# Edge-ordering phase: storing the gathered source rows to DRAM from the sync queue while they are normalised in place

A Trainium2 kernel in raw Bass, reviewed for correctness before it was run.

## The reference

~~~python
import numpy as np
import jax
import jax.numpy as jnp
def _softmax(x, axis=-1):
    return jax.nn.softmax(x, axis=axis)
def _gelu(x):
    return jax.nn.gelu(x, approximate=True)
def _silu(x):
    return jax.nn.silu(x)
def _sigmoid(x):
    return jax.nn.sigmoid(x)
def _layernorm(x, axis=-1, eps=1e-05):
    m = jnp.mean(x, axis=axis, keepdims=True)
    v = jnp.var(x, axis=axis, keepdims=True)
    return (x - m) / jnp.sqrt(v + eps)
def _scatter_add(tgt, idx, src, axis=0):
    return tgt.at[idx].add(src)
def _segment_sum(src, seg, n):
    return jax.ops.segment_sum(src, seg, n)
kernel_name = 'mk_gnn_preln_d4_gnn_r64_6c6e98'
def setup_inputs(seed: int=0):
    np.random.seed(seed)
    _w = jnp.asarray
    def _rec_inputs():
        import jax
        import jax.numpy as jnp
        _gk = jax.random.key(seed)
        x = -0.0005121 + 1.001 * jax.random.normal(jax.random.fold_in(_gk, 1), (100000, 32), jnp.float32)
        src = jax.random.randint(jax.random.fold_in(_gk, 2), (50000,), 0, 100000, jnp.int32)
        dst = jax.random.randint(jax.random.fold_in(_gk, 3), (50000,), 0, 100000, jnp.int32)
        _o = jnp.argsort(dst, stable=True)
        src = src[_o]
        dst = dst[_o]
        edge_attr_3 = jax.random.uniform(jax.random.fold_in(_gk, 11), (50000, 3), jnp.float32, 0.0, 1)
        edge_attr_8 = -0.00010739 + 0.99994 * jax.random.normal(jax.random.fold_in(_gk, 12), (50000, 8), jnp.float32)
        return (x, src, dst, edge_attr_3, edge_attr_8)
    x, src, dst, edge_attr_3, edge_attr_8 = _rec_inputs()
    def _L0_gnn_setup():
        import jax, jax.numpy as jnp
        import numpy as np
        N_NODES = 100000
        N_EDGES = 25000
        D = 32
        H = 2 * D
        EPS = 1e-07
        def _edge_softmax(logits, dst, num_nodes):
            m = jax.ops.segment_max(logits, dst, num_segments=num_nodes)
            e = jnp.exp(logits - m[dst])
            s = jax.ops.segment_sum(e, dst, num_segments=num_nodes)
            return e / s[dst]
        key = jax.random.key(seed)
        ks = jax.random.split(key, 6)
        x = jax.random.normal(ks[0], (N_NODES, D), dtype=jnp.float32)
        edge_index = jax.random.randint(ks[1], (2, N_EDGES), 0, N_NODES, dtype=jnp.int64)
        beta = jnp.ones((1,), dtype=jnp.float32)
        W1 = jax.random.normal(ks[2], (D, H), dtype=jnp.float32) * (1.0 / np.sqrt(D))
        b1 = jnp.zeros((H,), dtype=jnp.float32)
        W2 = jax.random.normal(ks[3], (H, D), dtype=jnp.float32) * (1.0 / np.sqrt(H))
        b2 = jnp.zeros((D,), dtype=jnp.float32)
        return {'x': x, 'edge_index': edge_index, 'beta': beta, 'W1': W1, 'b1': b1, 'W2': W2, 'b2': b2}
    _L0_gnn_all = _L0_gnn_setup()
    _L0_gnn_in = {k: v for k, v in _L0_gnn_all.items() if k in ('beta', 'W1', 'b1', 'W2', 'b2')}
    del _L0_gnn_all
    def _L1_gnn_setup():
        import jax, jax.numpy as jnp
        import numpy as np
        N_NODES = 50000
        N_EDGES = 12500
        C_IN = 32
        C_OUT = 32
        BN_EPS = 1e-05
        def batch_norm(h, gamma, beta):
            mean = jnp.mean(h, axis=0)
            var = jnp.mean((h - mean) ** 2, axis=0)
            return (h - mean) * jax.lax.rsqrt(var + BN_EPS) * gamma + beta
        key = jax.random.key(seed)
        ks = jax.random.split(key, 8)
        x = jax.random.normal(ks[0], (N_NODES, C_IN), dtype=jnp.float32)
        edge_index = jax.random.randint(ks[1], (2, N_EDGES), 0, N_NODES, dtype=jnp.int64)
        s1 = 1.0 / np.sqrt(2 * C_IN)
        s2 = 1.0 / np.sqrt(C_OUT)
        W1 = jax.random.uniform(ks[2], (2 * C_IN, C_OUT), jnp.float32, -s1, s1)
        b1 = jax.random.uniform(ks[3], (C_OUT,), jnp.float32, -s1, s1)
        W2 = jax.random.uniform(ks[4], (C_OUT, C_OUT), jnp.float32, -s2, s2)
        b2 = jax.random.uniform(ks[5], (C_OUT,), jnp.float32, -s2, s2)
        gamma1 = jnp.ones((C_OUT,), jnp.float32)
        beta1 = jnp.zeros((C_OUT,), jnp.float32)
        gamma2 = jnp.ones((C_OUT,), jnp.float32)
        beta2 = jnp.zeros((C_OUT,), jnp.float32)
        return {'x': x, 'W1': W1, 'b1': b1, 'gamma1': gamma1, 'beta1': beta1, 'W2': W2, 'b2': b2, 'gamma2': gamma2, 'beta2': beta2, 'edge_index': edge_index}
    _L1_gnn_all = _L1_gnn_setup()
    _L1_gnn_in = {k: v for k, v in _L1_gnn_all.items() if k in ('W1', 'b1', 'gamma1', 'beta1', 'W2', 'b2', 'gamma2', 'beta2')}
    del _L1_gnn_all
    def _L2_gnn_setup():
        import jax, jax.numpy as jnp
        import numpy as np
        DIM = 3
        K = 3
        S = 2 ** DIM
        KTOT = K ** DIM
        N_NODES = 100000
        N_EDGES = 25000
        C_IN = 32
        C_OUT = 32
        _BITS = np.array([[s >> d & 1 for d in range(DIM)] for s in range(S)], dtype=np.int32)
        _STRIDES = np.array([K ** d for d in range(DIM)], dtype=np.int32)
        def spline_basis(edge_attr):
            pos = edge_attr * (K - 1)
            lo = jnp.floor(pos)
            frac = pos - lo
            lo = lo.astype(jnp.int32)
            bits = jnp.asarray(_BITS)
            bits_f = bits.astype(edge_attr.dtype)
            basis = jnp.prod(bits_f[None] * frac[:, None, :] + (1.0 - bits_f[None]) * (1.0 - frac[:, None, :]), axis=-1)
            idx = jnp.clip(lo[:, None, :] + bits[None], 0, K - 1)
            wi = jnp.sum(idx * jnp.asarray(_STRIDES), axis=-1)
            return (basis, wi)
        def spline_conv(x, edge_index, basis, wi, weight, root, bias):
            n = x.shape[0]
            src, dst = (edge_index[0], edge_index[1])
            xW = jnp.einsum('ni,kio->nko', x, weight)
            msg = jnp.zeros((src.shape[0], weight.shape[2]), dtype=x.dtype)
            for s in range(S):
                msg = msg + basis[:, s, None] * xW[src, wi[:, s]]
            out = jax.ops.segment_sum(msg, dst, num_segments=n)
            deg = jax.ops.segment_sum(jnp.ones((dst.shape[0],), dtype=x.dtype), dst, num_segments=n)
            out = out / jnp.clip(deg, 1.0)[:, None]
            return out + x @ root + bias
        key = jax.random.key(seed)
        ks = jax.random.split(key, 10)
        x = jax.random.normal(ks[0], (N_NODES, C_IN), dtype=jnp.float32)
        edge_index = jax.random.randint(ks[1], (2, N_EDGES), 0, N_NODES, dtype=jnp.int32)
        edge_attr = jax.random.uniform(ks[2], (N_EDGES, DIM), dtype=jnp.float32)
        scale = 0.1
        w1 = jax.random.normal(ks[3], (KTOT, C_IN, C_OUT), dtype=jnp.float32) * scale
        root1 = jax.random.normal(ks[4], (C_IN, C_OUT), dtype=jnp.float32) * scale
        b1 = jnp.zeros((C_OUT,), dtype=jnp.float32)
        w2 = jax.random.normal(ks[5], (KTOT, C_OUT, C_OUT), dtype=jnp.float32) * scale
        root2 = jax.random.normal(ks[6], (C_OUT, C_OUT), dtype=jnp.float32) * scale
        b2 = jnp.zeros((C_OUT,), dtype=jnp.float32)
        return {'x': x, 'edge_index': edge_index, 'edge_attr': edge_attr, 'w1': w1, 'root1': root1, 'b1': b1, 'w2': w2, 'root2': root2, 'b2': b2}
    _L2_gnn_all = _L2_gnn_setup()
    _L2_gnn_in = {k: v for k, v in _L2_gnn_all.items() if k in ('w1', 'root1', 'b1', 'w2', 'root2', 'b2')}
    del _L2_gnn_all
    def _L3_gnn_setup():
        import jax, jax.numpy as jnp
        import numpy as np
        N_NODES = 100000
        N_EDGES = 25000
        NODE_DIM = 32
        EDGE_DIM = 8
        NUM_LAYERS = 3
        NEG_SLOPE = 0.01
        EPS = 0.0
        key = jax.random.key(seed)
        ks = jax.random.split(key, 7)
        x = jax.random.normal(ks[0], (N_NODES, NODE_DIM), dtype=jnp.float32)
        edge_attr = jax.random.normal(ks[1], (N_EDGES, EDGE_DIM), dtype=jnp.float32)
        W = jax.random.normal(ks[2], (NUM_LAYERS, NODE_DIM, NODE_DIM), dtype=jnp.float32) / np.sqrt(NODE_DIM)
        b = jax.random.normal(ks[3], (NUM_LAYERS, NODE_DIM), dtype=jnp.float32) * 0.01
        We = jax.random.normal(ks[4], (NUM_LAYERS, EDGE_DIM, NODE_DIM), dtype=jnp.float32) / np.sqrt(EDGE_DIM)
        be = jax.random.normal(ks[5], (NUM_LAYERS, NODE_DIM), dtype=jnp.float32) * 0.01
        edge_index = jax.random.randint(ks[6], (2, N_EDGES), 0, N_NODES, dtype=jnp.int64 if jax.config.jax_enable_x64 else jnp.int32)
        return {'x': x, 'edge_attr': edge_attr, 'W': W, 'b': b, 'We': We, 'be': be, 'edge_index': edge_index}
    _L3_gnn_all = _L3_gnn_setup()
    _L3_gnn_in = {k: v for k, v in _L3_gnn_all.items() if k in ('W', 'b', 'We', 'be')}
    del _L3_gnn_all
    return {'x': x, 'src': src, 'dst': dst, 'edge_attr_3': edge_attr_3, 'edge_attr_8': edge_attr_8, 'L0_gnn_beta': _L0_gnn_in['beta'], 'L0_gnn_W1': _L0_gnn_in['W1'], 'L0_gnn_b1': _L0_gnn_in['b1'], 'L0_gnn_W2': _L0_gnn_in['W2'], 'L0_gnn_b2': _L0_gnn_in['b2'], 'L1_gnn_W1': _L1_gnn_in['W1'], 'L1_gnn_b1': _L1_gnn_in['b1'], 'L1_gnn_gamma1': _L1_gnn_in['gamma1'], 'L1_gnn_beta1': _L1_gnn_in['beta1'], 'L1_gnn_W2': _L1_gnn_in['W2'], 'L1_gnn_b2': _L1_gnn_in['b2'], 'L1_gnn_gamma2': _L1_gnn_in['gamma2'], 'L1_gnn_beta2': _L1_gnn_in['beta2'], 'L2_gnn_w1': _L2_gnn_in['w1'], 'L2_gnn_root1': _L2_gnn_in['root1'], 'L2_gnn_b1': _L2_gnn_in['b1'], 'L2_gnn_w2': _L2_gnn_in['w2'], 'L2_gnn_root2': _L2_gnn_in['root2'], 'L2_gnn_b2': _L2_gnn_in['b2'], 'L3_gnn_W': _L3_gnn_in['W'], 'L3_gnn_b': _L3_gnn_in['b'], 'L3_gnn_We': _L3_gnn_in['We'], 'L3_gnn_be': _L3_gnn_in['be']}
def reference(x, src, dst, edge_attr_3, edge_attr_8, L0_gnn_beta, L0_gnn_W1, L0_gnn_b1, L0_gnn_W2, L0_gnn_b2, L1_gnn_W1, L1_gnn_b1, L1_gnn_gamma1, L1_gnn_beta1, L1_gnn_W2, L1_gnn_b2, L1_gnn_gamma2, L1_gnn_beta2, L2_gnn_w1, L2_gnn_root1, L2_gnn_b1, L2_gnn_w2, L2_gnn_root2, L2_gnn_b2, L3_gnn_W, L3_gnn_b, L3_gnn_We, L3_gnn_be):
    import jax
    import jax.numpy as jnp
    def _L0_gnn_ref(x, edge_index, beta, W1, b1, W2, b2):
        import jax, jax.numpy as jnp
        import numpy as np
        N_NODES = 100000
        N_EDGES = 25000
        D = 32
        H = 2 * D
        EPS = 1e-07
        def _edge_softmax(logits, dst, num_nodes):
            m = jax.ops.segment_max(logits, dst, num_segments=num_nodes)
            e = jnp.exp(logits - m[dst])
            s = jax.ops.segment_sum(e, dst, num_segments=num_nodes)
            return e / s[dst]
        n = x.shape[0]
        dst = edge_index[0]
        src = edge_index[1]
        edge_msg = jax.nn.relu(x[src]) + EPS
        alpha = _edge_softmax(beta * edge_msg, dst, n)
        h = jax.ops.segment_sum(edge_msg * alpha, dst, num_segments=n)
        h = jax.nn.relu(h @ W1 + b1) @ W2 + b2
        return h
    def _L1_gnn_ref(x, W1, b1, gamma1, beta1, W2, b2, gamma2, beta2, edge_index):
        import jax, jax.numpy as jnp
        import numpy as np
        N_NODES = 50000
        N_EDGES = 12500
        C_IN = 32
        C_OUT = 32
        BN_EPS = 1e-05
        def batch_norm(h, gamma, beta):
            mean = jnp.mean(h, axis=0)
            var = jnp.mean((h - mean) ** 2, axis=0)
            return (h - mean) * jax.lax.rsqrt(var + BN_EPS) * gamma + beta
        row, col = (edge_index[0], edge_index[1])
        ef = jnp.concatenate([x[row], x[col]], axis=-1)
        h = jax.nn.relu(batch_norm(ef @ W1 + b1, gamma1, beta1))
        h = jax.nn.relu(batch_norm(h @ W2 + b2, gamma2, beta2))
        out = jax.ops.segment_sum(h, row, num_segments=x.shape[0])
        return out
    def _L2_gnn_ref(x, edge_index, edge_attr, w1, root1, b1, w2, root2, b2):
        import jax, jax.numpy as jnp
        import numpy as np
        DIM = 3
        K = 3
        S = 2 ** DIM
        KTOT = K ** DIM
        N_NODES = 100000
        N_EDGES = 25000
        C_IN = 32
        C_OUT = 32
        _BITS = np.array([[s >> d & 1 for d in range(DIM)] for s in range(S)], dtype=np.int32)
        _STRIDES = np.array([K ** d for d in range(DIM)], dtype=np.int32)
        def spline_basis(edge_attr):
            pos = edge_attr * (K - 1)
            lo = jnp.floor(pos)
            frac = pos - lo
            lo = lo.astype(jnp.int32)
            bits = jnp.asarray(_BITS)
            bits_f = bits.astype(edge_attr.dtype)
            basis = jnp.prod(bits_f[None] * frac[:, None, :] + (1.0 - bits_f[None]) * (1.0 - frac[:, None, :]), axis=-1)
            idx = jnp.clip(lo[:, None, :] + bits[None], 0, K - 1)
            wi = jnp.sum(idx * jnp.asarray(_STRIDES), axis=-1)
            return (basis, wi)
        def spline_conv(x, edge_index, basis, wi, weight, root, bias):
            n = x.shape[0]
            src, dst = (edge_index[0], edge_index[1])
            xW = jnp.einsum('ni,kio->nko', x, weight)
            msg = jnp.zeros((src.shape[0], weight.shape[2]), dtype=x.dtype)
            for s in range(S):
                msg = msg + basis[:, s, None] * xW[src, wi[:, s]]
            out = jax.ops.segment_sum(msg, dst, num_segments=n)
            deg = jax.ops.segment_sum(jnp.ones((dst.shape[0],), dtype=x.dtype), dst, num_segments=n)
            out = out / jnp.clip(deg, 1.0)[:, None]
            return out + x @ root + bias
        basis, wi = spline_basis(edge_attr)
        h = jax.nn.elu(spline_conv(x, edge_index, basis, wi, w1, root1, b1))
        h = jax.nn.elu(spline_conv(h, edge_index, basis, wi, w2, root2, b2))
        return h
    def _L3_gnn_ref(x, edge_attr, W, b, We, be, edge_index):
        import jax, jax.numpy as jnp
        import numpy as np
        N_NODES = 100000
        N_EDGES = 25000
        NODE_DIM = 32
        EDGE_DIM = 8
        NUM_LAYERS = 3
        NEG_SLOPE = 0.01
        EPS = 0.0
        src = edge_index[0]
        dst = edge_index[1]
        n = x.shape[0]
        for l in range(NUM_LAYERS):
            e = edge_attr @ We[l] + be[l]
            msg = jax.nn.relu(x[src] + e)
            agg = jax.ops.segment_sum(msg, dst, num_segments=n)
            h = (1.0 + EPS) * x + agg
            x = jax.nn.leaky_relu(h @ W[l] + b[l], negative_slope=NEG_SLOPE)
        return x
    edge_index = jnp.stack([src, dst])
    h = jnp.maximum(_layernorm(x, axis=-1), 0.0)
    x = x + _L0_gnn_ref(h, edge_index, L0_gnn_beta, L0_gnn_W1, L0_gnn_b1, L0_gnn_W2, L0_gnn_b2)
    h = jnp.maximum(_layernorm(x, axis=-1), 0.0)
    x = x + _L1_gnn_ref(h, L1_gnn_W1, L1_gnn_b1, L1_gnn_gamma1, L1_gnn_beta1, L1_gnn_W2, L1_gnn_b2, L1_gnn_gamma2, L1_gnn_beta2, edge_index)
    h = jnp.maximum(_layernorm(x, axis=-1), 0.0)
    x = x + _L2_gnn_ref(h, edge_index, edge_attr_3, L2_gnn_w1, L2_gnn_root1, L2_gnn_b1, L2_gnn_w2, L2_gnn_root2, L2_gnn_b2)
    h = jnp.maximum(_layernorm(x, axis=-1), 0.0)
    x = x + _L3_gnn_ref(h, edge_attr_8, L3_gnn_W, L3_gnn_b, L3_gnn_We, L3_gnn_be, edge_index)
    return x
_drawn_inputs = setup_inputs
def setup_inputs(seed=0):
    import zlib
    import numpy as np
    out = dict(_drawn_inputs(seed))
    spreads = {'L0_gnn_b1': (0.0, 0.1),
     'L0_gnn_b2': (0.0, 0.1),
     'L1_gnn_gamma1': (1.0, 0.2),
     'L1_gnn_beta1': (0.0, 0.1),
     'L1_gnn_gamma2': (1.0, 0.2),
     'L1_gnn_beta2': (0.0, 0.1),
     'L2_gnn_b1': (0.0, 0.479),
     'L2_gnn_b2': (0.0, 0.1)}
    factors = {'L1_gnn_b1': 8.0, 'L1_gnn_b2': 8.0, 'L3_gnn_b': 8.0, 'L3_gnn_be': 8.0}
    for name, (base, spread) in spreads.items():
        noise = np.random.default_rng([zlib.crc32(name.encode()), seed]).standard_normal(out[name].shape)
        drawn = base * np.exp(spread * noise) if base else spread * noise
        out[name] = jnp.asarray(drawn.astype(out[name].dtype))
    for name, factor in factors.items():
        out[name] = (out[name] * factor).astype(out[name].dtype)
    return out
~~~

## The kernel before

This version failed with a semaphore race:

~~~text
SemaphoreRace: DVE (I-5706) waits for semaphore $133 sort_akept0 >= 16, which can be met by SP (I-421) (incremented it to 16) and also by SP (I-517) (incremented it to 208): on hardware the wait may pass after either.
~~~

Parts that the change does not touch are left out, as marked.

~~~python
from contextlib import ExitStack
import concourse.bass as bass
from concourse import mybir
F32 = mybir.dt.float32
I32 = mybir.dt.int32
ALU = mybir.AluOpType
ACT = mybir.ActivationFunctionType
AX = mybir.AxisListType
P = 128
D = 32
CH = 8
BIG = 1.0e30
FAR = 8388608.0
class Names:
    pass
class Link:
    def __init__(self, eng, sem):
        self.eng, self.sem, self.base, self.n = eng, sem, 0, 0
    def at(self, base):
        self.base, self.n = base, 0
    def inc(self, ins):
        self.n += 1
# ... lines 23 to 57 left out
class Phase:
# ... lines 59 to 69 left out
    def sb(self, n, s, d=F32):
        return self.ctx.enter_context(self.nc.sbuf_tensor(f"{self.name}_{n}", s, d))
    def sb2(self, n, s, d=F32):
        return [self.sb(f"{n}{i}", s, d) for i in range(2)]
    def ps(self, n, s=(P, 512), d=F32):
        return self.ctx.enter_context(self.nc.psum_tensor(f"{self.name}_{n}", list(s), d))
    def sem(self, n):
        self.sems.append(self.nc.alloc_semaphore(name=f"{self.name}_{n}"))
# ... lines 78 to 170 left out
SR, SF = 98, 512
FAKE = 100000
TOP = 3.0e38
G2, Q4 = 2, SF // P
GQ = G2 * Q4
# ... lines 176 to 317 left out
class Join:
# ... lines 319 to 354 left out
        act.wait_ge(self.turned, 4)
        act.copy(n.XW[1][:, :, :], n.psW[:, :, :]).then_inc(self.keep, 1)
    def forward(self, v, link, key, slot):
        n, g = self.net, self.g
        X, XW, C, CW = n.X, n.XW, n.C, n.CW
        flat2 = lambda t: flat_of(t[:, :, :])
        link.inc(v.memset(X[0][:, 0, :], 300000.0))
        link.inc(v.memset(X[0][:, 1, :], -1.0))
        link.inc(v.memset(flat2(XW[0]), 0.0))
        v.wait_ge(link.sem, link.base + link.n)
        link.inc(v.tensor_scalar(X[0][0:SR, 0, :], key[:, 0, :], 2.0, None, ALU.mult))
        link.inc(v.tensor_scalar(X[0][0:SR, 1, :], key[:, 1, :], 2.0, 1.0, ALU.mult, ALU.add))
        link.inc(v.tensor_scalar(XW[0][0:SR, 0, :], slot[:, :], 1.0, None, ALU.add))
        link.inc(v.tensor_scalar(XW[0][0:SR, 1, :], slot[:, :], -1.0, -1.0, ALU.mult, ALU.add))
        v.wait_ge(link.sem, link.base + link.n)
        pair = lambda t: (t[:, 0, :], t[:, 1, :])
        n.exchange_with(v, link, pair(X[0]), pair(X[1]), pair(XW[0]), pair(XW[1]), self.past[0], n.gap[:, 0:SF])
        v.sem_inc(self.ask, 1)
        v.wait_ge(self.crossed, 2)
        link(v.tensor_copy(C[0][:, :, :], n.psC[:, :, :]))
        v.wait_ge(self.keep, 1)
        at = 0
        for j in range(6, -1, -1):
            d = 1 << j
            m = lambda t: t.rearrange("p (q n d) -> p q n d", q=GQ, d=d)
            n.exchange_with(v, link, rows(C[at], d, P), rows(C[1 - at], d, P), rows(CW[at], d, P), rows(CW[1 - at], d, P),
                            m(self.past[7 - j]), m(n.gap[:, 0:SF]))
            at = 1 - at
        v.sem_inc(self.ask, 1)
        v.wait_ge(self.turned, 2)
        link(v.tensor_copy(X[1][:, :, :], n.psT[:, :, :]))
        v.wait_ge(self.keep, 2)
        at = 1
        for j in range(8, -1, -1):
            d = 1 << j
            m = lambda t: t.rearrange("p (n d) -> p n d", d=d)
            n.exchange_with(v, link, halves(flat2(X[at]), d), halves(flat2(X[1 - at]), d), halves(flat2(XW[at]), d),
                            halves(flat2(XW[1 - at]), d), m(self.past[16 - j]), m(n.gap[:, 0:SF]))
            at = 1 - at
    def match(self, v, link):
        n, NP = self.net, float(self.g.NP)
        K, V = flat_of(n.X[0][:, :, :]), flat_of(n.XW[0][:, :, :])
        f = lambda t: t[:, :, :].rearrange("p q r -> p (q r)")
        aS, aK, bS, bK = f(n.C[0]), f(n.C[1]), f(n.CW[0]), f(n.CW[1])
        t0, t1 = n.mask[:, :], n.gap[:, :]
        link.inc(v.memset(self.nought[:, :], 0.0))
        for r in self.run:
            link.inc(v.memset(r[:, :], 0.0))
        link.inc(v.tensor_scalar(aS, V, 0.0, None, ALU.max))
        link.inc(v.tensor_scalar(bS, V, -1.0, 0.0, ALU.mult, ALU.max))
        link.inc(v.tensor_scalar(t0, V, 0.0, None, ALU.is_gt))
        link.inc(v.tensor_scalar(t1, V, 0.0, None, ALU.is_lt))
        link.inc(v.tensor_scalar(bK, K, -1.0, 400000.0, ALU.mult, ALU.add))
        v.wait_ge(link.sem, link.base + link.n)
        link.inc(v.scalar_tensor_tensor(aK, K, 1.0, t0, ALU.add, ALU.mult))
        link.inc(v.tensor_tensor(bK, bK, t1, ALU.mult))
        v.wait_ge(link.sem, link.base + link.n)
        for t in (aS, aK):
            link.inc(v.tensor_tensor_scan(t, self.nought[:, :], t, 0.0, ALU.add, ALU.max))
        for t in (bS, bK):
            link.inc(v.tensor_tensor_scan(t[:, ::-1], self.nought[:, :], t[:, ::-1], 0.0, ALU.add, ALU.max))
        v.wait_ge(link.sem, link.base + link.n)
        for i, t in enumerate((aS, aK)):
            link.inc(v.tensor_copy(self.edge[0][:, :, i:i + 1], t.rearrange("p (h f) -> p h f", h=2)[:, :, SF - 1:SF]))
        for i, t in enumerate((bS, bK)):
            link.inc(v.tensor_copy(self.edge[1][:, :, i:i + 1], t.rearrange("p (h f) -> p h f", h=2)[:, :, 0:1]))
        v.wait_ge(link.sem, link.base + link.n)
        v.sem_inc(self.ask, 1)
        v.wait_ge(self.told, 1)
        z = self.nought[0:2, 0:2 * P]
        link.inc(v.tensor_tensor_scan(self.run[0][:, 1:2 * P + 1], z, self.ps[0:2, 0:2 * P], 0.0, ALU.add, ALU.max))
        link.inc(v.tensor_tensor_scan(self.run[1][:, 0:2 * P][:, ::-1], z, self.ps[0:2, 2 * P:4 * P][:, ::-1], 0.0, ALU.add, ALU.max))
        v.wait_ge(link.sem, link.base + link.n)
        v.sem_inc(self.ask, 1)
        v.wait_ge(self.told, 2)
        link(v.tensor_copy(self.carry[:, :, :, :], n.psC[:, 0, 0:8].rearrange("p (w h i) -> p w h i", w=2, h=2)))
        half = lambda t, h: t[:, h * SF:(h + 1) * SF]
        for h in range(2):
            c = lambda way, i: self.carry[:, way, h, i:i + 1]
            link.inc(v.tensor_scalar(half(aS, h), half(aS, h), c(0, 0), -NP - 1.0, ALU.max, ALU.add))
            link.inc(v.scalar_tensor_tensor(half(t0, h), half(aK, h), c(0, 1), half(K, h), ALU.max, ALU.is_equal))
            link.inc(v.tensor_scalar(half(bS, h), half(bS, h), c(1, 0), -NP - 1.0, ALU.max, ALU.add))
            link.inc(v.tensor_scalar(half(bK, h), half(bK, h), c(1, 1), -399999.0, ALU.max, ALU.add))
        v.wait_ge(link.sem, link.base + link.n)
        link.inc(v.tensor_tensor(aS, aS, t0, ALU.mult))
        link.inc(v.scalar_tensor_tensor(t1, K, -1.0, bK, ALU.mult, ALU.is_equal))
        v.wait_ge(link.sem, link.base + link.n)
        link(v.tensor_tensor(bS, bS, t1, ALU.mult))
        link(v.scalar_tensor_tensor(V, aS, NP, bS, ALU.add, ALU.add))
    def back(self, v, link):
        n = self.net
        XW, CW = n.XW, n.CW
        flat2 = lambda t: flat_of(t[:, :, :])
        def undo(of, to, m, d):
            (lo, hi), (x, y) = of, to
            link(v.tensor_tensor(d, hi, lo, ALU.subtract))
            link(v.tensor_tensor(d, d, m, ALU.mult))
            link.inc(v.tensor_tensor(x, lo, d, ALU.add))
            link.inc(v.tensor_tensor(y, hi, d, ALU.subtract))
            v.wait_ge(link.sem, link.base + link.n)
        at = 0
        for j in range(9):
            d = 1 << j
            m = lambda t: t.rearrange("p (n d) -> p n d", d=d)
            undo(halves(flat2(XW[at]), d), halves(flat2(XW[1 - at]), d), m(self.past[16 - j]), m(n.gap[:, 0:SF]))
            at = 1 - at
        v.sem_inc(self.ask, 1)
        v.wait_ge(self.crossed, 6)
        link(v.tensor_copy(CW[0][:, :, :], self.grid))
        at = 0
        for j in range(7):
            d = 1 << j
            m = lambda t: t.rearrange("p (q n d) -> p q n d", q=GQ, d=d)
            undo(rows(CW[at], d, P), rows(CW[1 - at], d, P), m(self.past[7 - j]), m(n.gap[:, 0:SF]))
            at = 1 - at
        v.sem_inc(self.ask, 1)
        v.wait_ge(self.turned, 6)
        link(v.tensor_copy(XW[1][:, :, :], n.psT[:, :, :]))
        pair = lambda t: (t[:, 0, :], t[:, 1, :])
        undo(pair(XW[1]), pair(XW[0]), self.past[0], n.gap[:, 0:SF])
def picks(g, pool, rows, idx, table, got):
    N = len(got)
    for c in range(g.NCH):
        if c >= N:
            pool.wait_ge(got[c % N], 16 * CH * (c // N))
        gather_from(g, pool, table, idx, rows, c, c * CH, got[c % N])
    for i in range(N):
        pool.wait_ge(got[i], 16 * CH * ((g.NCH + N - 1 - i) // N))
def flag_segments(g, v, link, key, F, before, after, edged, count):
    W, N = g.W, g.N
    link.inc(v.tensor_tensor(F.same[:, 1:W], key[:, 1:W], key[:, 0:W - 1], ALU.is_equal))
    link.inc(v.tensor_tensor(F.last[:, 0:W - 1], key[:, 1:W], key[:, 0:W - 1], ALU.not_equal))
    v.wait_ge(edged, count)
    link.inc(v.tensor_tensor(F.same[:, 0:1], key[:, 0:1], before[:, :], ALU.is_equal))
    link(v.tensor_tensor(F.last[:, W - 1:W], key[:, W - 1:W], after[:, :], ALU.not_equal))
    link(v.tensor_tensor_scan(F.pfx[:, :], F.same[:, :], g.zerow[:, :], 1.0, ALU.mult, ALU.add))
    link(v.tensor_scalar(F.own[:, :], key[:, :], float(N - 1), None, ALU.min))
    link(v.tensor_scalar(F.out[:, :], F.last[:, :], -FAR, FAR, ALU.mult, ALU.add))
    link(v.tensor_tensor(F.out[:, :], F.out[:, :], key[:, :], ALU.add))
def order_edges(g, a, A, B, H, QA, PB):
    E, W, N = g.E, g.W, g.N
    NR = 4
    S0 = 112
    FULL, REST = g.FULL, g.REST
    with Phase(g, "sort") as ph:
        padded, blank, loaded, dgot, made, chain = (ph.sem(n) for n in ("padded", "blank", "loaded", "dgot", "made", "chain"))
        rgot, rows_made, tabled = ph.sem("rgot"), ph.sem("rows_made"), ph.sem("tabled")
        decoded, kept, back, ends, edged = (ph.sem(n) for n in ("decoded", "kept", "back", "ends", "edged"))
        joined, pkept, pback, ranked, qkept, qback = (ph.sem(n) for n in ("joined", "pkept", "pback", "ranked", "qkept", "qback"))
        egot, estored = [ph.sem(f"egot{i}") for i in range(NR)], [ph.sem(f"estored{i}") for i in range(NR)]
        agot, akept = [ph.sem(f"agot{i}") for i in range(NR)], [ph.sem(f"akept{i}") for i in range(NR)]
        act_in, act_out = ph.sem("ln_in"), ph.sem("ln_out")
        key = ph.sb("key", [SR, G2, SF], I32)
        slot, low = ph.sb("slot", [SR, SF], I32), ph.sb("low", [SR, SF], I32)
        keyf, number = ph.sb("keyf", [SR, G2, SF]), ph.sb("number", [SR, G2, SF], I32)
        ri, pi = ph.sb("ri", [P, 2, SR], I32), ph.sb("pi", [P, 1], I32)
        raw = ph.sb("raw", [P, 2, W], I32)
        ring = [ph.sb(f"ring{i}", [P, CH, D]) for i in range(NR)]
        K = ph.sb2("k", [P, W])
        before, after = ph.sb2("before", [P, 1]), ph.sb2("after", [P, 1])
        t = [Names(), Names()]
        for i in range(2):
            t[i].s, t[i].var, t[i].sd, t[i].rs = (ph.sb(f"ln_{n}{i}", [P, CH]) for n in ("s", "var", "sd", "rs"))
            t[i].xc, t[i].sq = ph.sb(f"ln_xc{i}", [P, CH, D]), ph.sb(f"ln_sq{i}", [P, CH, D])
        space = H[:, :, :].rearrange("p w f -> p (w f)")
        raw3, raw8 = (space[:, o * W:(o + n) * W].rearrange("p (w c) -> p w c", c=n) for o, n in ((0, 3), (3, 8)))
        table = space[:, 11 * W:(11 + g.CB) * W].rearrange("p (w c) -> p w c", c=g.CB)
        net = Network(ph, g)
        join = Join(ph, g, net, space)
        block = ph.block()
        R0 = E // SF
        rest = E - R0 * SF
        whole = 96
        def pieces(t, d, r):
            yield t[0:S0], d[0:S0 * W].rearrange(r, w=W)
            yield t[S0:FULL], d[S0 * W:FULL * W].rearrange(r, w=W)
        @block.sync
        def _(sp):
            sp.wait_ge(padded, 1)
            for i, (d, sem) in enumerate(((a["dst"], dgot), (a["src"], rgot))):
                for to, of in pieces(raw[:, i, :], d, "(p w) -> p w"):
                    sp.dma_start(to, of).then_inc(sem, 16)
                sp.dma_start(raw[FULL:FULL + 1, i, 0:REST], d[FULL * W:E].rearrange("(p w) -> p w", p=1)).then_inc(sem, 16)
            sp.wait_ge(padded, 2)
            for i, d in enumerate((a["src"], a["dst"])):
                sp.dma_start(key[0:whole, i, :], d[0:whole * SF].rearrange("(p f) -> p f", f=SF)).then_inc(loaded, 16)
                sp.dma_start(key[whole:R0, i, :], d[whole * SF:R0 * SF].rearrange("(p f) -> p f", f=SF)).then_inc(loaded, 16)
                sp.dma_start(key[R0:R0 + 1, i, 0:rest], d[R0 * SF:E].rearrange("(p f) -> p f", p=1)).then_inc(loaded, 16)
            sp.wait_ge(blank, 1)
            for to_, d in ((raw3, a["edge_attr_3"]), (raw8, a["edge_attr_8"])):
                for to, of in pieces(to_, d, "(p w) c -> p w c"):
                    sp.dma_start(to, of).then_inc(rgot, 16)
                sp.dma_start(to_[FULL:FULL + 1, 0:REST, :], d[FULL * W:E, :].rearrange("(p w) c -> p w c", p=1)).then_inc(rgot, 16)
            sp.wait_ge(rows_made, 3)
            sp.dma_start(g.b_edges.rearrange("(p w) c -> p w c", w=W), table).then_inc(tabled, 16)
            for c in range(g.NCH):
                sp.wait_ge(egot[c % NR], 16 * CH * (c // NR + 1))
                sp.dma_start(lin(g, g.xe_tab, c), ring[c % NR][:, :, :]).then_inc(estored[c % NR], 16)
            for c in range(g.NCH):
                sp.wait_ge(agot[c % NR], 16 * CH * (c // NR + 1))
                sp.dma_start(lin(g, g.xd_lin, c), H[:, c * CH:(c + 1) * CH, :]).then_inc(akept[c % NR], 16)
            for i in range(NR):
                sp.wait_ge(akept[i], 16 * ((g.NCH + NR - 1 - i) // NR))
        @block.gpsimd
        def _(pool):
            pool.memset(raw[:, :, :], N - 1).then_inc(padded, 1)
            pool.memset(key[:, :, :], FAKE).then_inc(padded, 1)
            pool.iota(slot[:, :], [[1, SF]], base=0, channel_multiplier=SF).then_inc(made, 1)
            pool.iota(ri[:, 0, :], [[1, SR]], base=0, channel_multiplier=0).then_inc(made, 1)
            pool.iota(pi[:, :], [[1, 1]], base=0, channel_multiplier=1).then_inc(made, 1)
            pool.wait_ge(dgot, 16 * 3)
            for c in range(g.NCH):
                if c >= NR:
                    pool.wait_ge(estored[c % NR], 16 * (c // NR))
                gather_from(g, pool, a["x"], raw[:, 0, :], ring[c % NR], c, 0, egot[c % NR])
            for i in range(NR):
                pool.wait_ge(estored[i], 16 * ((g.NCH + NR - 1 - i) // NR))
            pool.wait_ge(back, 16 * 4)
            pool.wait_ge(joined, 1)
            picks(g, pool, H, g.idx_a, g.xe_tab, agot)
        @block.tensor
        def _(pe):
            net.tensor(pe, 2, True)
            join.tensor(pe)
            net.tensor(pe, 2, False)
            net.tensor(pe, 1, False)
        @block.scalar
        def _(act):
            act.wait_ge(rgot, 16 * 9)
            act.copy(table[:, :, 1:4], raw3).then_inc(rows_made, 1)
            act.copy(table[:, :, 4:12], raw8).then_inc(rows_made, 1)
            net.scalar(act, 2, True)
            act.wait_ge(decoded, 1)
            for i in range(2):
                act.dma_start(g.idx_lin[i].rearrange("(p f) -> p f", f=SF), number[:, i, :]).then_inc(kept, 16)
                act.dma_start(g.key_lin[i].rearrange("(p f) -> p f", f=SF), keyf[:, i, :]).then_inc(kept, 16)
            act.wait_ge(kept, 16 * 4)
            for i, to in enumerate((g.idx_a, g.idx_b)):
                act.dma_start(to[:, :], g.idx_lin[i].rearrange("(p w) -> p w", w=W)).then_inc(back, 16)
                act.dma_start(K[i][:, :], g.key_lin[i].rearrange("(p w) -> p w", w=W)).then_inc(back, 16)
            join.scalar(act)
            act.wait_ge(back, 16 * 4)
            act.wait_ge(ends, 4)
            for i in range(2):
                act.dma_start(before[i][1:P, :], K[i][0:P - 1, W - 1:W]).then_inc(edged, 16)
                act.dma_start(after[i][0:P - 1, :], K[i][1:P, 0:1]).then_inc(edged, 16)
            act.wait_ge(joined, 1)
            act.dma_start(g.pb_lin.rearrange("(p f) -> p f", f=SF), net.XW[0][0:SR, 0, :]).then_inc(pkept, 16)
            act.wait_ge(pkept, 16)
            act.dma_start(PB[:, :], g.pb_lin.rearrange("(p w) -> p w", w=W)).then_inc(pback, 16)
            net.scalar(act, 2, False)
            net.scalar(act, 1, False)
            act.wait_ge(ranked, 1)
            act.dma_start(g.qa_lin.rearrange("(p f) -> p f", f=SF), net.CW[0][0:SR, 0:Q4, :].rearrange("p q r -> p (q r)").bitcast(I32)).then_inc(qkept, 16)
            for c in range(g.NCH):
                norm_act(g, act, act_in, act_out, c + 1, CH, t[c % 2])
            act.wait_ge(qkept, 16)
            act.dma_start(QA[:, :], g.qa_lin.rearrange("(p w) -> p w", w=W)).then_inc(qback, 16)
            act.wait_ge(qback, 16)
            act.wait_ge(pback, 16)
        @block.vector
        def _(v):
            link = Link(v, chain)
            X = net.X
            words = lambda t, lists: t[0:SR, 0:lists, :]
            grid = lambda t: t[0:SR, 0:G2 * SF].rearrange("p (g f) -> p g f", f=SF)
            def encode(of, payload, lists, middle, shift):
                up, down = grid(net.mask[:, :])[:, 0:lists, :], grid(net.gap[:, :])[:, 0:lists, :]
                high, sign = up.bitcast(I32), down.bitcast(I32)
                link.inc(v.tensor_scalar(up, of, -middle, None, ALU.add))
                link.inc(v.tensor_scalar(down, of, -1.0, middle, ALU.mult, ALU.add))
                v.wait_ge(chain, link.n)
                link(v.tensor_tensor(up, up, down, ALU.max))
                link.inc(v.tensor_scalar(high, up, 255.5, None, ALU.add))
                link.inc(v.tensor_scalar(sign, of, middle, None, ALU.is_lt))
                v.wait_ge(chain, link.n)
                link.inc(v.tensor_scalar(high, high, shift, None, ALU.logical_shift_left))
                link.inc(v.tensor_scalar(sign, sign, 31, None, ALU.logical_shift_left))
                v.wait_ge(chain, link.n)
                link(v.tensor_tensor(high, high, sign, ALU.bitwise_or))
                link(v.tensor_tensor(words(X[0], lists).bitcast(I32), high, payload, ALU.bitwise_or))
            v.memset(space[:, 0:11 * W], 0.0).then_inc(blank, 1)
            net.top(v, link)
            for c in net.CW:
                link.inc(v.memset(c[:, :, :], 0.0))
            v.wait_ge(chain, link.n)
            link(v.memset(net.CW[0][:, :, 64:SR], 1.0))
            for i in range(2):
                v.memset(before[i][:, :], -1.0).then_inc(ends, 1)
                v.memset(after[i][:, :], -2.0).then_inc(ends, 1)
            v.wait_ge(made, 3)
            net.signs(v, link, ri, pi)
            link(v.tensor_scalar(low[:, :], slot[:, :], 32767, None, ALU.bitwise_and))
            v.wait_ge(loaded, 16 * 6)
            encode(key[:, :, :], over(low[:, :], 1, G2), 2, 49999.5, 15)
            link(v.tensor_scalar(X[0][0:SR, 1, :], X[0][0:SR, 1, :], -1.0, None, ALU.mult))
            v.wait_ge(rgot, 16 * 9)
            v.tensor_copy(table[:, :, 0], raw[:, 1, :]).then_inc(rows_made, 1)
            net.vector(v, link, 2, True)
            sorted_, bits = words(X[0], 2), words(X[1], 2).bitcast(I32)
            link(v.tensor_scalar(bits, sorted_.bitcast(I32), 32767, None, ALU.bitwise_and))
            link(v.scalar_tensor_tensor(number[:, :, :], words(net.XW[0], 2), 32768.0, bits, ALU.mult, ALU.add))
            up = grid(net.mask[:, :])
            link.inc(v.tensor_scalar(bits, sorted_.bitcast(I32), 15, 65535, ALU.arith_shift_right, ALU.bitwise_and))
            for i in range(2):
                link.inc(v.tensor_scalar(up[:, i, :], sorted_[:, i, :], 0.0, None, ALU.is_gt if i == 0 else ALU.is_lt))
            v.wait_ge(chain, link.n)
            link.inc(v.tensor_scalar(keyf[:, :, :], bits, -255.5, None, ALU.add))
            link.inc(v.tensor_scalar(up, up, 2.0, -1.0, ALU.mult, ALU.add))
            v.wait_ge(chain, link.n)
            link(v.tensor_tensor(keyf[:, :, :], keyf[:, :, :], up, ALU.mult))
            link(v.tensor_scalar(keyf[:, :, :], keyf[:, :, :], 49999.5, None, ALU.add))
            v.sem_inc(decoded, 1)
            v.wait_ge(tabled, 16)
            join.forward(v, link, keyf, slot)
            join.match(v, link)
            join.back(v, link)
            v.sem_inc(joined, 1)
            payload = lambda lists: net.CW[0][0:SR, 0:lists * Q4, :].rearrange("p (g q) r -> p g (q r)", q=Q4).bitcast(I32)
            link.inc(v.tensor_copy(payload(2)[:, 0, :], slot[:, :]))
            link.inc(v.tensor_copy(payload(2)[:, 1, :], net.XW[0][0:SR, 1, :]))
            net.top(v, link)
            encode(number[:, :, :], payload(2), 2, 25087.5, 16)
            net.vector(v, link, 2, False)
            link(v.tensor_scalar(payload(2), words(X[0], 2).bitcast(I32), 65535, None, ALU.bitwise_and))
            encode(payload(2)[:, 0:1, :], payload(2)[:, 1:2, :], 1, 25087.5, 16)
            net.vector(v, link, 1, False)
            link(v.tensor_scalar(payload(1), words(X[0], 1).bitcast(I32), 65535, None, ALU.bitwise_and))
            v.sem_inc(ranked, 1)
            v.wait_ge(back, 16 * 4)
            for i, F in enumerate((A, B)):
                flag_segments(g, v, link, K[i], F, before[i], after[i], edged, 16 * 4)
            def centre(c):
                b, h = t[c % 2], H[:, c * CH:(c + 1) * CH, :]
                v.wait_ge(agot[c % NR], 16 * CH * (c // NR + 1))
                link(v.tensor_reduce(b.s[:, :], h, AX.X, ALU.add))
                link(v.tensor_scalar(b.s[:, :], b.s[:, :], -1.0 / D, None, ALU.mult))
                link(v.tensor_tensor(b.xc[:, :, :], h, over(b.s[:, :], 2, D), ALU.add))
                link(v.tensor_tensor(b.sq[:, :, :], b.xc[:, :, :], b.xc[:, :, :], ALU.mult))
                v.tensor_reduce(b.var[:, :], b.sq[:, :, :], AX.X, ALU.add).then_inc(act_in, 1)
            def scale(c):
                b, h = t[c % 2], H[:, c * CH:(c + 1) * CH, :]
                v.wait_ge(act_out, c + 1)
                link(v.reciprocal(b.rs[:, :], b.sd[:, :]))
                v.wait_ge(akept[c % NR], 16 * (c // NR + 1))
                link(v.scalar_tensor_tensor(h, b.xc[:, :, :], 0.0, over(b.rs[:, :], 2, D), ALU.max, ALU.mult))
                link.inc(v.tensor_scalar(h, h, 1e-7, None, ALU.add))
            for c in range(g.NCH):
                centre(c)
                if c:
                    scale(c - 1)
            scale(g.NCH - 1)
            v.wait_ge(chain, link.n)
def norm_dve(v, link, act_in, act_out, count, x, n, t, out):
    link(v.tensor_reduce(t.s[:, 0:n], x, AX.X, ALU.add))
    link(v.tensor_scalar(t.s[:, 0:n], t.s[:, 0:n], -1.0 / D, None, ALU.mult))
    link(v.tensor_tensor(t.xc[:, 0:n, :], x, over(t.s[:, 0:n], 2, D), ALU.add))
    link(v.tensor_tensor(t.sq[:, 0:n, :], t.xc[:, 0:n, :], t.xc[:, 0:n, :], ALU.mult))
    v.tensor_reduce(t.var[:, 0:n], t.sq[:, 0:n, :], AX.X, ALU.add).then_inc(act_in, 1)
    v.wait_ge(act_out, count)
    link(v.reciprocal(t.rs[:, 0:n], t.sd[:, 0:n]))
    return v.scalar_tensor_tensor(out, t.xc[:, 0:n, :], 0.0, over(t.rs[:, 0:n], 2, D), ALU.max, ALU.mult)
def norm_act(g, act, act_in, act_out, count, n, t):
    act.wait_ge(act_in, count)
    act.activation(t.sd[:, 0:n], t.var[:, 0:n], ACT.Sqrt, bias=g.eps[:, :], scale=1.0 / D).then_inc(act_out, 1)
def norm_tiles(ph, n):
    t = Names()
    t.s, t.var, t.sd, t.rs = (ph.sb(f"ln_{name}", [P, n]) for name in ("s", "var", "sd", "rs"))
    t.xc, t.sq = ph.sb("ln_xc", [P, n, D]), ph.sb("ln_sq", [P, n, D])
    return t
def carry_tiles(ph, F):
    c = Names()
    c.F = F
    c.edge, c.turned = ph.sb("edge", [P, 2, F]), ph.sb("turned", [F, 2, P])
    c.run, c.carry = ph.sb("run", [F, P + 1]), ph.sb("carry", [P, F])
    c.ask, c.told = ph.sem("ask"), ph.sem("told")
    bank = ph.ps("carryps")
    c.ps = [bank[:, 0:P], bank[:, P:2 * P], bank[:, 2 * P:2 * P + F]]
    return c
def carry_dve(v, link, c, base, col, mult, kind="sum", back=False):
    F = c.F
    at = 0
    for piece, m in zip(col, mult):
        w = piece.shape[-1]
        link.inc(v.tensor_copy(c.edge[:, 0, at:at + w], piece))
        link.inc(v.tensor_copy(c.edge[:, 1, at:at + w], m))
        at += w
    link.inc(v.memset(c.run[:, P:P + 1] if back else c.run[:, 0:1], 0.0))
    v.wait_ge(link.sem, link.base + link.n)
    v.sem_inc(c.ask, 1)
    v.wait_ge(c.told, base + 1)
    link(v.tensor_copy(c.turned[:, 0, :], c.ps[0][0:F, 0:P]))
    link(v.tensor_copy(c.turned[:, 1, :], c.ps[1][0:F, 0:P]))
    if kind == "max":
        link(v.tensor_scalar(c.turned[:, 1, :], c.turned[:, 1, :], -1.0, BIG, ALU.add, ALU.mult))
        v.tensor_tensor_scan(c.run[:, 1:P + 1], c.turned[:, 1, :], c.turned[:, 0, :], -BIG, ALU.add, ALU.max).then_inc(c.ask, 1)
    elif back:
        v.tensor_tensor_scan(c.run[:, 0:P][:, ::-1], c.turned[:, 1, ::-1], c.turned[:, 0, ::-1], 0.0, ALU.mult, ALU.add).then_inc(c.ask, 1)
    else:
        v.tensor_tensor_scan(c.run[:, 1:P + 1], c.turned[:, 1, :], c.turned[:, 0, :], 0.0, ALU.mult, ALU.add).then_inc(c.ask, 1)
    v.wait_ge(c.told, base + 2)
    link(v.tensor_copy(c.carry[:, :], c.ps[2][:, 0:F]))
def carry_pe(g, pe, c, base, back=False):
    F = c.F
# ... lines 759 to 764 left out
def scan_sum(g, v, link, c, base, buf, A, n=D):
    W = g.W
# ... lines 767 to 780 left out
def layer0_edges(g, a, A, B, H):
    W = g.W
    F = 8
    NR = 4
    q_, BN = g.NPART, 20
    fills = g.NPER // BN
    with Phase(g, "l0") as ph:
# ... lines 788 to 802 left out
        KG = 4
# ... lines 804 to 1092 left out
def layer1_rest(g, A, Z, ZT, PB, stats):
    W, N = g.W, g.N
    NB = 2 * CH * D
# ... lines 1096 to 1150 left out
    with Phase(g, "l1s") as ph:
        NR = 4
# ... lines 1153 to 1189 left out
def close_segments(g, B, M, table, ph_name, count=None, scale=None, bias=None):
    W = g.W
# ... lines 1192 to 1229 left out
def spline_weights(g, W2, W01, EA):
    W = g.W
    with Phase(g, "basis") as ph:
        lk, loaded, made = ph.sem("lk"), ph.sem("loaded"), ph.sem("made")
        row = ph.sb("row", [P, W, g.CB])
        WT = ph.sb("WT", [P, W, 3, 3])
# ... lines 1236 to 1746 left out
def last_edges(g, B, M, out):
    N, W = g.N, g.W
# ... lines 1749 to 1822 left out
def all_nodes(g, out):
    BN = 2 * CH
    q = g.NPART
    steps = g.NPER // BN
    NS = 4
    LAST = steps % NS
    ROUNDS = steps // NS
    PE_N, ACT_N, DVE_N = 11, 13, 13
    with Phase(g, "nodes") as ph:
# ... lines 1832 to 1879 left out
        def _(pe):
# ... lines 1881 to 1886 left out
            def body(k, sts, first):
                A, V = ACT_N * k, DVE_N * k
# ... lines 1889 to 1918 left out
        def _(act):
# ... lines 1920 to 1925 left out
            def body(k, sts, first):
                T = PE_N * k
# ... lines 1928 to 1955 left out
        def _(v):
# ... lines 1957 to 1965 left out
            def body(k, sts, first):
                A, V = ACT_N * k, DVE_N * k
# ... lines 1968 to 1990 left out
def build(nc, a, out):
    E, N = a["src"].shape[0], a["x"].shape[0]
# ... lines 1993 to 2005 left out
    with ExitStack() as ctx:
        sb = lambda n, s, d=F32, c=ctx: c.enter_context(nc.sbuf_tensor(n, s, d))
        dram = lambda n, s, d=F32: nc.dram_tensor(n, s, d, kind="Internal").ap()
        g.hop = ctx.enter_context(nc.semaphore("hop"))
# ... lines 2010 to 2042 left out
        B = flags("b")
        B.other = sb("b_other", [P, g.W], I32)
        with ExitStack() as c1:
# ... lines 2046 to 2049 left out
            A = flags("a", c1)
            load_weights(g, a)
            QA = sb("QA", [P, g.W], I32, c1)
            PB = sb("PB", [P, g.W], F32, c1)
            H = sb("H", [P, g.W, D], F32, c1)
# ... lines 2055 to 2061 left out
        EA = sb("EA", [P, g.W, 9])
        QB = sb("QB", [P, g.W], I32)
        spline_weights(g, W2, W01, EA)
        inv = sb("inv", [P, g.W, 1])
        M = sb("M", [P, g.W, D])
        S = sb("S", [P, g.W, D])
# ... lines 2068 to 2078 left out
_INS = ['x', 'src', 'dst', 'edge_attr_3', 'edge_attr_8', 'L0_gnn_beta', 'L0_gnn_W1', 'L0_gnn_b1', 'L0_gnn_W2', 'L0_gnn_b2', 'L1_gnn_W1', 'L1_gnn_b1', 'L1_gnn_gamma1', 'L1_gnn_beta1', 'L1_gnn_W2', 'L1_gnn_b2', 'L1_gnn_gamma2', 'L1_gnn_beta2', 'L2_gnn_w1', 'L2_gnn_root1', 'L2_gnn_b1', 'L2_gnn_w2', 'L2_gnn_root2', 'L2_gnn_b2', 'L3_gnn_W', 'L3_gnn_b', 'L3_gnn_We', 'L3_gnn_be']
_OUTS = [((100000, 32), 'float32')]
def kernel(**inputs):
# ... lines 2082 to 2087 left out
    for name in _INS:
        v = _np.ascontiguousarray(inputs[name])
        arrays[f"in_{name}_dram"] = v
        args[name] = nc.dram_tensor(f"in_{name}_dram", v.shape, _mybir.dt.from_np(v.dtype), kind="ExternalInput").ap()
    outs = []
    for i, (shape, dtype) in enumerate(_OUTS):
        dt = _mybir.dt.from_np(_np.dtype(dtype))
        outs.append(nc.dram_tensor(f"out_{i}_dram", shape, dt, kind="ExternalOutput").ap())
# ... lines 2096 to 2099 left out
~~~

## The change

After the sort, GpSimd gathers each edge's row from `g.xe_tab` straight into `H`. The sync queue writes every chunk of raw rows to `g.xd_lin`, and the Vector engine then normalises the chunk in place. Four `akept` semaphores are shared round-robin by the chunk stores. The change makes each store wait for the previous store on its semaphore, so each count stands for one definite chunk.

~~~diff
--- before.py
+++ after.py
@@ -551,8 +551,10 @@
                 sp.wait_ge(egot[c % NR], 16 * CH * (c // NR + 1))
                 sp.dma_start(lin(g, g.xe_tab, c), ring[c % NR][:, :, :]).then_inc(estored[c % NR], 16)
             for c in range(g.NCH):
                 sp.wait_ge(agot[c % NR], 16 * CH * (c // NR + 1))
+                if c >= NR:
+                    sp.wait_ge(akept[c % NR], 16 * (c // NR))
                 sp.dma_start(lin(g, g.xd_lin, c), H[:, c * CH:(c + 1) * CH, :]).then_inc(akept[c % NR], 16)
             for i in range(NR):
                 sp.wait_ge(akept[i], 16 * ((g.NCH + NR - 1 - i) // NR))
         @block.gpsimd
~~~

## The check

The check is the build for the chip, then a run in the instruction-level simulator with its race detector on. The run must end, and the outputs must be finite and agree with the reference within bounds. The ways it can end:

A. it passes
B. a data race: two accesses to the same memory (SBUF, PSUM or DRAM) that nothing orders, a PSUM bank conflict among them
C. a semaphore race: a wait that different increments can meet, or an increment or clear that is not ordered with a wait and can change what the wait sees
D. deadlock or hang: instructions wait on each other for ever, whether the build finds the cycle, the simulator stops, or the run times out
E. NaN or inf turns up in an output or on the way
F. wrong values: finite, but they differ from the reference by more than the check allows
G. a read of memory that was never written or still holds another tile's data, or an access out of bounds
H. the build refuses the kernel: no space, an operand or instruction that the hardware rules do not allow, or a check of the builder such as low-precision accumulation
I. the chip stops the program with an error

## The review, before the run

**Sizes.** `SR * SF` = 98·512 = 50176 = 128·392, so W = 392, and with `CH` = 8 `NCH` = 49. With `NR` = 4, `akept[0]` serves chunks 0, 4, …, 48, which is 13 stores and 208 counts. The reported I-421 and I-517 are 96 instructions apart. That is 48 trips of one wait and one DMA, so they are chunks 0 and 48.

**The reported race.** Before the change up to 13 stores on one semaphore could be in flight. The Vector wait `v.wait_ge(akept[c % NR], 16 * (c // NR + 1))` therefore did not identify its chunk. This matches what the Trainium skill's page "DMA: Bandwidth & Descriptors" says about DMAs that share a semaphore: engine completions of a later one can fill the count.

**After the change.** `sp.wait_ge(akept[c % NR], 16 * (c // NR))` runs before the store of chunk c.
- c = 4 waits for 16, when only store 0 has been issued on that semaphore.
- c = 48 waits for 192, when twelve stores have been issued.
- At most one store per semaphore is in flight, so the increments form a chain through SP.
- The Vector's wait for 16 can first be met only by store 0, its wait for 32 only by store 4, and so on up to 208.
- The guard `if c >= NR` covers all four semaphores.
- The closing waits are 208 for i = 0 and 192 for i = 1..3, equal to what is issued.

**Same pattern elsewhere in the phase.** `agot` is chained by `picks`: `pool.wait_ge(got[c % N], 16 * CH * (c // N))`. `centre(0)` and `centre(1)` waited on `agot` before the reported instruction and were not flagged, so the detector accepts a chain of this kind with several waiting engines. `estored` and `egot` are chained through the ring.

**Deadlock.** SP waits on its own earlier store, already issued, and on `agot`. `picks` waits on `back`, `joined` and `agot`, never on `akept`. No cycle.

**Data in `H`.**
- The gather writes chunk c. SP and `centre(c)` read it after `agot`. `scale(c)` overwrites it after `akept`. Chunks are disjoint, and so are their rows in `xd_lin`.
- Earlier uses of `H` as `space` end before `joined`. The `table` store is covered by `v.wait_ge(tabled, 16)`, and GpSimd waits for `joined` before gathering.

**Norm buffers.** `t[c % 2]` is reused by `centre(c + 2)` after `scale(c)`, which has waited for `act_out` ≥ c + 1. ScalarE writes `sd` again only after `act_in` reaches c + 3, behind the linked `reciprocal`. Safe.

**Other counts.** `rgot` 9·16, `loaded` 6·16, `kept`, `back` and `edged` 4·16 each: every wait asks for the full total. `pkept`, `pback`, `qkept` and `qback` carry one DMA each.

**XW[0] against ACT's `pb_lin` store.** After `joined`, the Vector engine copies `XW[0]` and then calls `net.top` and `net.vector(..., False)`, whose bodies are left out. A write to `XW[0]` there that nothing orders after the store would race with it. It would also have come earlier than I-5706, which was reported first, so this is probably clean.

**Numerics.** The change moves no values. Sort keys stay normal floats: 256<<15 = 2^23 at the bottom, and 50256<<15 is below the inf exponent. Indices up to 50176 are exact in fp32.

**Build.** The change adds one ordinary wait, with no operand or space effect.

**Least trust.** The phases after this one are not shown. Layer 0, layer 1 with `PB`, and the spline and last-edge phases may not have run under the detector since the join was added. Another unthrottled store ring or a misuse of `QA`/`PB` could surface there. Nothing visible shows one.

Chances: A 63%, B 9%, C 11%, D 4%, E 2%, F 7%, G 2%, H 1%, I 1%.

Forecast: A

## The result

The version passed the check. It also gave the right result on a Trainium2 chip.

## Why

The version before the change decides most of this. It differs only by two lines and failed with "DVE (I-5706) waits for semaphore $133 sort_akept0 >= 16, which can be met by SP (I-421) (incremented it to 16) and also by SP (I-517) (incremented it to 208)". With the two lines the check passes, so they closed that race and no later fault that the check can find was hidden behind it.

**What was open before.** The slice `keyf[:, i, :]`, of shape `[SR, SF]`, and the tile `K` `[P, W]` hold one list in two layouts, so W = 98·512/128 = 392 and there are 49 chunks of 8. `akept[0]` serves chunks 0, 4, …, 48, thirteen stores, which gives the 208 of the message. The store loop waited only for `agot`, that is, for the gather. Several stores on one semaphore could be in flight, so a count of 16 did not name chunk 0.

The Vector engine then overwrites `H` under that count: `v.wait_ge(akept[c % NR], 16 * (c // NR + 1))` stands just before the `scalar_tensor_tensor` into `h`. On hardware the store could still have been reading raw rows. The Trainium skill's page "DMA: Bandwidth & Descriptors" describes this for two DMAs that share a semaphore: early engine completions of the later one can fill the count of the earlier one.

**What holds now.** `if c >= NR: sp.wait_ge(akept[c % NR], 16 * (c // NR))` stands before the store. Chunk 4 waits for 16 when one store has been issued on its semaphore; chunk 48 waits for 192 when twelve have. At most one store per semaphore is in flight, so each multiple of 16 is first reached by one definite store. The Vector wait for chunk c therefore proves that store c has landed.

**No deadlock.** The store that SP waits for stands four trips earlier in SP's own stream and is already issued. GpSimd waits for `back` and `joined` before `picks`, and `picks` waits for its own `agot` counts; none of the waits shown there is on `akept`, so nothing SP needs depends on the Vector engine releasing a chunk.

**The end of the phase.** SP's closing waits ask for 208 on `akept[0]` and 192 on the other three, exactly what is issued. The new wait never covers the last store on each semaphore; these closing waits do so on SP, and `scale` waits for the same counts on the Vector engine.

**Slips in the new wait** (not run):
- `16 * (c // NR + 1)` in the new wait would ask chunk 4 for 32 with only 16 issued. SP would stand before the store that supplies the rest.
- `16 * (c // NR - 1)` would allow two stores in flight on one semaphore, and the ambiguity would remain.
- Putting the wait on another index than `c % NR`, with the count unchanged, would wait on another semaphore than the one that store c increments.

**Neighbours of the same shape.** `picks` chains `agot` with `pool.wait_ge(got[c % N], 16 * CH * (c // N))`. The ring stores wait for `egot`, whose next gather waits for `estored`. These lines did not change.

**Not settled.** No run shows whether the old version would have given wrong rows on a chip. The time cost of the new waits is not shown. The bodies left out, such as the network's and the later phases', are vouched for by the pass and not by reading.

## On a chip

Right values in the simulator alone, without its race detector, would leave open whether DMA completions spread over many engines can meet a shared count in an order that the simulated run did not take; this rests on the skill page about DMA. Here the new wait leaves one store in flight per semaphore, by the code, and the version also gave the right result on a Trainium2 chip, though one right run alone would not exclude a race.

## The review in hindsight

The forecast of A was right. The deciding step was "At most one store per semaphore is in flight, so the increments form a chain through SP", backed by the counts at chunks 4 and 48. The deadlock check was sound as well: it placed the awaited store earlier in SP's own stream and showed that `picks` does not wait on `akept`.

One inference was weaker than it looked. On `XW[0]` and ACT's `pb_lin` store the review said a race "would also have come earlier than I-5706, which was reported first, so this is probably clean". That assumes the detector reports faults in the order of execution and stops at the first. The message does not show this. The remark that `centre(0)` and `centre(1)` "were not flagged" leans on the same assumption. Both places turned out clean, but it is the pass that shows it, and the review did hedge the first with "probably".

## What to carry to other kernels

When DMAs share a few semaphores round-robin and a consumer waits for less than the full total, check that the waits of the issuing queue, directly or through another engine, prove the DMAs that this count covers complete before it issues one there that the count does not cover. A consumer's correct-looking partial count is not enough if a DMA that it covers and a later one that it does not cover can be in flight on the semaphore together. Check that the new wait asks for exactly what has already been issued, at the first reuse and at the last trip. Keep the closing waits, since the per-trip wait never covers the last DMA on each semaphore.
